# A change to a kernel

A Trainium2 kernel in raw Bass. Each change is traced through the code before it is run; then its result is given, and at the end why.

## The inputs

The reference program's inputs, by name, type and shape:

~~~text
L0_attn_x: float32 [1, 2048, 128]
L0_attn_Wk: float32 [128, 128]
L0_attn_bk: float32 [128]
L0_attn_Wv: float32 [128, 128]
L0_attn_bv: float32 [128]
L0_attn_ln_g: float32 [128]
L0_attn_ln_b: float32 [128]
L0_attn_Wo: float32 [128, 128]
L0_attn_bo: float32 [128]
L0_ffn_Wqkv: float32 [6, 128, 3072]
L0_ffn_q_scale: float32 [6, 64]
L0_ffn_k_scale: float32 [6, 64]
L0_ffn_Wo: float32 [6, 1024, 128]
L0_ffn_ln_g: float32 [6, 128]
L0_ffn_ln_b: float32 [6, 128]
L0_ffn_W1: float32 [6, 128, 682]
L0_ffn_b1: float32 [6, 682]
L0_ffn_W2: float32 [6, 341, 128]
L0_ffn_b2: float32 [6, 128]
L0_c: float32 [1, 128]
L0_wmod: float32 [128, 768]
~~~

## The kernel

This version passes the check below. Parts that the changes do not touch are left out, as marked.

~~~python
import numpy as np
import concourse.bass as bass
from concourse import mybir
from contextlib import ExitStack
F32 = mybir.dt.float32
BF16 = mybir.dt.bfloat16
I32 = mybir.dt.int32
ALU = mybir.AluOpType
ACT = mybir.ActivationFunctionType
AX = mybir.AxisListType.X
N, D = 2048, 128
P = 128
NT = N // P
LAYERS, H, DH, W = 6, 16, 64, 32
HP = H // 2
NW = P // W
INNER = H * DH
DI = 341
# ... lines 19 to 24 stand in the diff
MASKED = -1e30
RSQRT_MAGIC = 0x5F3759DF
C_ID, C_TRI, C_ONE, C_AVG, C_CEN, C_MASK, C_MASK0 = 0, 128, 256, 384, 512, 640, 704
# ... lines 28 to 34 stand in the diff
A_MOD, A_T1, A_KV, A_CUM, A_T2, A_WO, A_T3, C_T = range(1, 9)
FREE = 1
NEWTON = 3
NORM_LINKS = 1 + 2 + 3 * NEWTON
PERM = [[0, 1, 2, 3], [1, 0, 3, 2], [2, 3, 0, 1], [3, 2, 1, 0]]
SIGN = [[1, 1, 1, 1], [-1, 1, -1, 1], [-1, 1, 1, -1], [-1, -1, 1, 1]]
def program(nc, x_d, cst_d, row_d, c_d, wmod_d, wkv_d, woa_d, tab_d, scl_d, wqkv_d, wo_d, w1_d, w2_d, prm_d,
            out_d):
    ctx = ExitStack()
    with ctx:
        def sb(name, shape, dt=F32):
            return ctx.enter_context(nc.sbuf_tensor(name, shape, dt))
        def sem(name):
            return ctx.enter_context(nc.semaphore(name))
        cst = sb("cst", [P, C_END])
# ... lines 50 to 54 left out
        xT = sb("xT", [P, 1 + N])
        wbuf = sb("wbuf", [P, 3 * INNER])
        wo = sb("wo", [P, HP, D])
        w1 = sb("w1", [P, 2 * DI])
        w2 = sb("w2", [P, 3, D])
        prm = sb("prm", [P, LAYERS, L_END])
        pl = sb("pl", [P, L_END])
# ... lines 62 to 64 left out
        xs = sb("xs", [P, P])
        sq = sb("sq", [P, 2 * INNER])
        tr = sb("tr", [P, 4, 2, 512])
        t1, t2 = (tr[:, 2 * j:2 * j + 2, :, :].rearrange("p a b n -> p (a b n)") for j in range(2))
        u = sb("u", [P, 2 * INNER])
        ss = sb("ss", [P, 2 * H])
        rn = sb("rn", [P, 2 * H])
        ra = sb("ra", [P, 2 * H])
        vs = sb("vs", [P, 2, HP * DH])
        vf = sb("vf", [P, 2, NW, HP * DH])
        qT = sb("qT", [P, HP, P])
        kT = sb("kT", [P, 2, HP, W + P])
        pr = sb("pr", [P, H, 2 * W])
        mx = sb("mx", [P, H])
        rs = sb("rs", [P, H])
        ri = sb("ri", [P, H])
        pT = sb("pT", [P, HP, P])
# ... lines 82 to 90 stand in the diff
        ps = ctx.enter_context(nc.psum_tensor("ps", [P, 8, 512], F32))
        v_scr = nc.dram_tensor("v_scratch", [W + N, 2 * HP * DH], F32, kind="Internal").ap()
        in_x, in_cst, in_vec, in_wa = sem("in_x"), sem("in_cst"), sem("in_vec"), sem("in_wa")
        in_tab, in_prm, zero_row = sem("in_tab"), sem("in_prm"), sem("zero_row")
        in_wqkv, in_wo, in_w12 = sem("in_wqkv"), sem("in_wo"), sem("in_w12")
        cleared, tabs_ready, masks_ready = sem("cleared"), sem("tabs_ready"), sem("masks_ready")
        a_dve, a_act, a_pe = sem("a_dve"), sem("a_act"), sem("a_pe")
        xs_ready, proj_done, v_evac = sem("xs_ready"), sem("proj_done"), sem("v_evac")
        v_stored, v_frames = sem("v_stored"), sem("v_frames")
        squared, rotated, added, sq_summed, link = sem("squared"), sem("rotated"), sem("added"), sem("sq_summed"), sem("link")
        q_normed, k_normed, q_trans, k_trans = sem("q_normed"), sem("k_normed"), sem("q_trans"), sem("k_trans")
        q_evac, k_evac, k_carried = sem("q_evac"), sem("k_evac"), sem("k_carried")
        scored, max_ready, shifted, exp_done = sem("scored"), sem("max_ready"), sem("shifted"), sem("exp_done")
        sum_ready, rsum_ready = sem("sum_ready"), sem("rsum_ready")
# ... lines 105 to 120 stand in the diff
            for s in (v_evac, k_normed, v_frames, av_done, y_done, proj_done, k_trans, scored, rotated, v_stored, sq_summed,
                      f_ag, f_y, shifted, x_added, o_normed, added, p_trans, o_trans, f_x):
                sp.sem_inc(s, FREE)
            sp.dma_start(x1[:, :, :], x_d.rearrange("(t p) d -> p t d", p=P)).then_inc(in_x, 16)
            sp.dma_start(cst[:, :], cst_d).then_inc(in_cst, 16)
            sp.dma_start(st[:, 0:1], c_d).then_inc(in_vec, 16)
            sp.dma_start(wo[:, 0:6, :], wmod_d.rearrange("p (a d) -> p a d", d=D)).then_inc(in_vec, 16)
            sp.dma_start(row[:, :], row_d.partition_broadcast(P)).then_inc(in_vec, 16)
            sp.dma_start(w1[:, 0:256], wkv_d).then_inc(in_wa, 16)
            sp.dma_start(w1[:, 256:384], woa_d).then_inc(in_wa, 16)
            sp.dma_start(scl[:, :, :], scl_d.partition_broadcast(P)).then_inc(in_tab, 16)
            sp.dma_start(tab[:, :, :], tab_d.rearrange("(t p) c -> p t c", p=P)).then_inc(in_tab, 16)
            sp.dma_start(prm[:, :, :], prm_d).then_inc(in_prm, 16)
            sp.wait_ge(cleared, 1)
# ... lines 135 to 162 stand in the diff
            sp.wait_ge(v_stored, LAYERS * NT * 16 + FREE)
            sp.wait_ge(v_frames, LAYERS * NT * 64 + FREE)
        @block.gpsimd
        def _(pool):
            pool.memset(vf[:, :, :, :], 0.0).then_inc(cleared, 1)
            pool.memset(kT[:, :, :, :], 0.0).then_inc(cleared, 1)
            pool.memset(xT[:, 0:1], 0.0).then_inc(cleared, 1)
            pool.wait_ge(in_cst, 16)
            pool.tensor_copy(identb[:, :], ident).then_inc(masks_ready, 1)
            for m, c in enumerate((C_MASK, C_MASK0)):
                pool.tensor_copy(maskb[:, m, :, :], cst[:, c:c + 2 * W].unsqueeze(1).broadcast_to([P, 8, 2 * W])).then_inc(masks_ready, 1)
            def finish_qk(g):
                pool.wait_ge(k_trans, g * 2 + FREE)
                uh = u[:, :].rearrange("p (j c h d) -> p j c h d", j=2, c=2, d=DH)
                th = tr[:, :, :, :].rearrange("p (j c) s (h d) -> p j c s h d", j=2, d=DH)
                for j in range(2):
                    pool.wait_ge(rotated, g * 4 + 2 * j + 2 + FREE)
                    for x in range(2):
                        lo, hi = slice(32 * x, 32 * x + 32), slice(32 - 32 * x, 64 - 32 * x)
                        pool.tensor_tensor(uh[:, j, :, :, lo], th[:, j, :, 0, :, lo], th[:, j, :, 1, :, hi], ALU.add).then_inc(added, 1)
                pool.wait_ge(link, g * NORM_LINKS + NORM_LINKS)
                for j, done in enumerate((q_normed, k_normed)):
                    pool.wait_ge(added, g * 4 + 2 * j + 2 + FREE)
# ... lines 186 to 199 stand in the diff
            def did(ins, sem_=a_act):
                step[0] += 1
                ins.then_inc(sem_, 1)
                return step[0]
            act.wait_ge(in_vec, 48)
            assert did(act.activation(st[:, 1:2], st[:, 0:1], ACT.Exp, scale=-1.0)) == AA_EXPC
            act.wait_ge(a_dve, AD_XC1)
            assert did(act.activation(tok(t2), tok(t1), ACT.Square)) == AA_SQ1
            act.wait_ge(a_pe, A_T1)
            assert did(act.activation(u[:, 0:N], ps[:, 0:4, :].rearrange("p b n -> p (b n)"), ACT.Copy)) == AA_HT
            act.wait_ge(a_dve, AD_KV)
            assert did(act.activation(sq[:, 0:N], t1[:, 0:N], ACT.Square)) == AA_KSQ
            act.wait_ge(a_pe, A_CUM)
# ... lines 213 to 222 left out
            def evac_v(g):
                act.wait_ge(v_stored, g * 16 + FREE)
                for a in range(2):
                    act.wait_ge(proj_done, g * 6 + a + 5 + FREE)
                    act.activation(vs[:, a, :], ps[:, V_BANK[a], :], ACT.Copy).then_inc(v_evac, 1)
            def squares(g, chunks):
                act.wait_ge(sq_summed, g + FREE)
                for c in chunks:
                    act.wait_ge(proj_done, g * 6 + c + 1 + FREE)
                    act.activation(sq[:, c * 512:c * 512 + 512], ps[:, QK_BANK[c], :], ACT.Square).then_inc(squared, 1)
            def probabilities(g):
                act.wait_ge(shifted, g + 1 + FREE)
                act.activation(pr[:, :, :], pr[:, :, :], ACT.Exp, scale=8.0).then_inc(exp_done, 1)
            def evac_p(g):
                act.wait_ge(av_done, g + FREE)
                for b in range(2):
                    act.wait_ge(p_trans, g * 2 + b + 1 + FREE)
                    act.activation(pT[:, 4 * b:4 * b + 4, :], bank(2 + b), ACT.Copy).then_inc(p_evac, 1)
            def evac_q(g):
                act.wait_ge(scored, g + FREE)
                act.activation(kT[:, :, :, 0:W], kT[:, :, :, P:P + W], ACT.Copy, scale=cst[:, C_KS:C_KS + 1]).then_inc(k_carried, 1)
                for b in range(2):
                    act.wait_ge(q_trans, g * 2 + b + 1)
                    act.activation(qT[:, 4 * b:4 * b + 4, :], bank(2 + b), ACT.Copy).then_inc(q_evac, 1)
            def evac_k(g, b):
                act.wait_ge(k_carried, g + 1)
                act.wait_ge(k_trans, g * 2 + b + 1 + FREE)
                for a in range(2):
                    r = slice(DH * a, DH * a + DH)
                    act.activation(kT[r, a, 4 * b:4 * b + 4, W:W + P], bank(b)[r], ACT.Copy).then_inc(k_evac, 1)
            def evac_o(g):
                act.wait_ge(y_done, g + FREE)
                for b in range(2):
                    act.wait_ge(o_trans, g * 2 + b + 1 + FREE)
# ... lines 257 to 269 stand in the diff
                    probabilities(g)
                    squares(g + 2, (2, 3))
                    evac_v(g + 2)
                    evac_p(g)
                    evac_q(g + 1)
# ... lines 275 to 308 stand in the diff
            def did(ins):
                step[0] += 1
                ins.then_inc(a_pe, 1)
                return step[0]
            def tile(b, t):
                return ps[:, b + t // 4, (t % 4) * P:(t % 4) * P + P]
            pe.wait_ge(a_dve, AD_SILU)
            for j in range(2):
                mm = pe.matmul(ps[:, 6 + j, 0:384], st2[:, 0:P], wo[:, 3 * j:3 * j + 3, :], start=True, stop=True)
            assert did(mm) == A_MOD
            pe.wait_ge(a_dve, AD_H)
            for t in range(NT):
                mm = pe.transpose(tile(0, t), tok(sq)[:, t, :], ident)
# ... lines 322 to 325 left out
            for t in range(NT):
                mm = pe.matmul(ps[:, t // 2, (t % 2) * 256:(t % 2) * 256 + 256], u[:, t * P:t * P + P], w1[:, 0:256], start=True, stop=True)
            assert did(mm) == A_KV
            pe.wait_ge(a_dve, AD_PRE)
            for t in range(NT):
                mm = pe.matmul(tile(0, t), cst[:, C_TRI:C_TRI + P], tok(u)[:, t, :], start=True, stop=(t == 0))
                if t:
                    mm = pe.matmul(tile(0, t), cst[:, C_ONE:C_ONE + P], pre[:, t, :], start=False, stop=True)
            assert did(mm) == A_CUM
            pe.wait_ge(a_dve, AD_N)
            for t in range(NT):
                mm = pe.transpose(tile(4, t), tok(u)[:, t, :], ident)
            assert did(mm) == A_T2
            pe.wait_ge(a_act, AA_NT)
            for t in range(NT):
                mm = pe.matmul(tile(0, t), t1[:, t * P:t * P + P], w1[:, 256:384], start=True, stop=True)
            assert did(mm) == A_WO
            pe.wait_ge(a_dve, AD_H2)
# ... lines 344 to 359 stand in the diff
                    mm = pe.transpose(ps[:, bk, j * P:j * P + P], src[:, (4 * b + j) * P:(4 * b + j + 1) * P], ident)
                mm.then_inc(done, 1)
            def transpose_qk(g, projected):
                pe.wait_ge(q_normed, g + 1)
                pe.wait_ge(v_evac, projected * 2 + FREE)
                for b in range(2):
                    transpose4(2 + b, u[:, 0:INNER], b, q_trans)
                pe.wait_ge(k_normed, g + 1 + FREE)
                pe.wait_ge(rotated, projected * 4 - 2 + FREE)
                for b in range(2):
                    transpose4(b, u[:, INNER:2 * INNER], b, k_trans)
            def scores(g, m):
                pe.wait_ge(k_evac, g * 4 + 4)
                pe.wait_ge(q_evac, g * 2 + 2)
                pe.wait_ge(shifted, g + FREE)
                for b in range(2):
                    bk = ps[:, 4 + b, :]
# ... lines 377 to 384 left out
            def transpose_p(g, projected):
                pe.wait_ge(exp_done, g + 1)
                pf = pr[:, :, :].rearrange("p h n -> p (h n)")
                for b in range(2):
                    pe.wait_ge(v_evac, projected * 2 - 1 + b + FREE)
                    transpose4(2 + b, pf, b, p_trans)
            def values(g, projected):
                pe.wait_ge(v_frames, g * 64 + 64 + FREE)
                pe.wait_ge(o_normed, g + FREE)
                for b in range(2):
                    pe.wait_ge(rotated, projected * 4 - 1 + b + FREE)
                    pe.wait_ge(p_evac, g * 2 + 1 + b)
                    for j in range(4):
                        hp = 4 * b + j
                        for w in range(NW):
                            last = pe.matmul(ps[W * w:W * w + W, 6 + b, j * P:j * P + P],
                                             pT[:, hp, W * w:W * w + W], vf[:, :, w, hp * DH:hp * DH + DH],
                                             start=True, stop=True)
                last.then_inc(av_done, 1)
            def transpose_o(g, transposed):
                pe.wait_ge(o_normed, g + 1 + FREE)
                for b in range(2):
                    pe.wait_ge(q_evac, transposed * 2 - 1 + b)
                    transpose4(2 + b, o, b, o_trans)
            def project_o(g, transposed):
                pe.wait_ge(k_evac, transposed * 4 - 2)
                pe.wait_ge(x_added, g + FREE)
                for k in range(HP):
# ... lines 413 to 483 stand in the diff
            assert did(mm) == C_T
        @block.vector
        def _(v):
            step = [0]
            def did(ins):
                step[0] += 1
                ins.then_inc(a_dve, 1)
                v.wait_ge(a_dve, step[0])
                return step[0]
            def rsqrt(y, s, a):
                yield lambda: v.tensor_scalar(a.bitcast(I32), s.bitcast(I32), 1, None, ALU.arith_shift_right)
                yield lambda: v.tensor_scalar(y.bitcast(I32), a.bitcast(I32), -1.0, float(RSQRT_MAGIC), ALU.mult, ALU.add)
                for _ in range(NEWTON):
                    yield lambda: v.scalar_tensor_tensor(a, y, -0.5, y, ALU.mult, ALU.mult)
                    yield lambda: v.tensor_tensor(a, a, s, ALU.mult)
                    yield lambda: v.scalar_tensor_tensor(y, a, 1.5, y, ALU.add, ALU.mult)
            def centre(dst, src):
                do = did
                do(v.tensor_reduce(st[:, 0:NT], src, AX, ALU.add))
                do(v.tensor_scalar(st[:, 0:NT], st[:, 0:NT], -1.0 / D, None, ALU.mult))
                return do(v.tensor_tensor(dst, src, st[:, 0:NT].unsqueeze(2).broadcast_to([P, NT, D]), ALU.add))
# ... lines 505 to 587 left out
            def stage(t, g):
                v.wait_ge(proj_done, g * 6 + FREE)
                v.tensor_scalar(xs[0:64, :], xT[0:64, bass.ds(t * P + 1, P)], 1.0, None, ALU.mult).then_inc(xs_ready, 1)
                v.tensor_scalar(xs[64:P, :], xT[64:P, bass.ds(t * P, P)], 1.0, None, ALU.mult).then_inc(xs_ready, 1)
# ... lines 592 to 599 left out
            def sum_squares(g):
                v.wait_ge(squared, g * 4 + 4)
                v.tensor_reduce(ss[:, :], sq[:, :].rearrange("p (h d) -> p h d", d=DH), AX, ALU.add).then_inc(sq_summed, 1)
            def inv_norms(g):
                v.wait_ge(sq_summed, g + 1 + FREE)
                v.wait_ge(k_normed, g + FREE)
                v.tensor_scalar(ss[:, :], ss[:, :], NORM_GUARD, None, ALU.max).then_inc(link, 1)
                for n, newton in enumerate(rsqrt(rn[:, :], ss[:, :], ra[:, :])):
                    v.wait_ge(link, g * NORM_LINKS + n + 1)
                    newton().then_inc(link, 1)
            def shift_by_max(g):
                v.wait_ge(scored, g + 1 + FREE)
                v.wait_ge(p_trans, g * 2 + FREE)
                s = ps[:, 4:6, :].rearrange("p b (h n) -> p (b h) n", n=2 * W)
                v.tensor_reduce(mx[:, :], s, AX, ALU.max).then_inc(max_ready, 1)
                v.wait_ge(max_ready, g + 1)
                v.tensor_tensor(pr[:, :, :], s, mx[:, :].unsqueeze(2).broadcast_to([P, H, 2 * W]), ALU.subtract).then_inc(shifted, 1)
            def inv_sums(g):
                v.wait_ge(exp_done, g + 1)
                v.tensor_reduce(rs[:, :], pr[:, :, :], AX, ALU.add).then_inc(sum_ready, 1)
                v.wait_ge(sum_ready, g + 1)
                v.reciprocal(ri[:, :], rs[:, :]).then_inc(rsum_ready, 1)
            def output(g):
                v.wait_ge(rsum_ready, g + 1)
                v.wait_ge(av_done, g + 1 + FREE)
                v.wait_ge(o_trans, g * 2 + FREE)
                a = ps[:, 6:8, :].rearrange("p b (h n) -> p (b h) n", n=DH)
                v.tensor_tensor(o.rearrange("p (h n) -> p h n", n=DH), a,
                                ri[:, :].unsqueeze(2).broadcast_to([P, H, DH]), ALU.mult).then_inc(o_normed, 1)
            def add_x(t, g):
                v.wait_ge(y_done, g + 1 + FREE)
                xt = xT[:, bass.ds(t * P + 1, P)]
# ... lines 632 to 648 stand in the diff
                    shift_by_max(g)
                    rotate(t + 2, g + 2)
                    inv_sums(g)
                    output(g)
# ... lines 653 to 696 stand in the diff
            n = did(v.tensor_tensor(x1[:, :, :], x1[:, :, :], tok(t1), ALU.add))
            assert n == C_OUT, n
def rotary_tables():
    f = np.float32
    half = np.arange(0, DH, 2, dtype=f)
    inv_freq = (f(1) / np.power(f(10000), half / f(DH))).astype(f)
    pos = np.arange(N, dtype=f)
    freqs = (pos[:, None] * inv_freq[None, :]).astype(f).astype(np.float64)
    base = ((half + f(0.4 * DH)) / f(1.4 * DH)).astype(np.float64)
    scale = base[None, :] ** ((np.arange(N) % P - P // 2) / (W // 2))[:, None]
# ... lines 707 to 736 left out
    qs, ks = a["L0_ffn_q_scale"], a["L0_ffn_k_scale"]
    w2 = np.zeros((LAYERS, 3 * P, D), f)
# ... lines 739 to 767 left out
~~~

## The check

Each version is built for the chip and then run in the instruction-level simulator with its race detector on. The run must end, and the outputs must be finite and agree with the reference within bounds. A version can fail by a data race, a semaphore race, a deadlock, NaN or inf, wrong values, a read of memory that it has not written, or a refusal by the build. The simulator fills memory that was never written with NaN and refuses most reads of bytes that still belong to an earlier tile. The race detector takes semaphore waits and drains, with what follows from them, as order. Queue order serves between TensorE's matmuls and transposes, except in the row-tile case below; on another engine it does not order a compute instruction's write after an earlier compute instruction's read, whatever the distance. It also counts as data races, when nothing orders them, two engines on one PSUM bank and 32-partition quadrant, reads included; two matmuls from different row tiles of one tiling mode into one bank and quadrant; and two Pool instructions in which different Q7 cores both read or both write the same 16 partitions, the cores being counted from each operand's start partition. A wait on an engine's compute instruction covers its earlier compute instructions. Most reads of SBUF or PSUM bytes last written under another tensor's name are refused, padding included.

## Change 1, to the kernel above

~~~diff
--- before.py
+++ after.py
@@ -19,6 +19,7 @@
 CH = 512
 NC_ = N // CH
 NQ = N * D // (P * 4)
+PARTS = [(0, NT - CH // P), (NT - CH // P, NT)]
 KT = [128, 128, DI - 256]
 LN_EPS = 1e-5
 NORM_GUARD = 1e-24
@@ -28,7 +29,9 @@
 C_KS, C_RSQ, C_EPS, C_END = 768, 769, 785, 786
 R_BKV, R_G, R_B, R_BO, R_END = 0, 256, 384, 512, 640
 L_G, L_B, L_B2, L_BA, L_BG, L_END = 0, 1, 2, 3, 6, 9
-GATE_BANK, A_BANK = [0, 1, 2], [3, 4, 5]
+GATE_BANK, A_BANK, Y_BANK = 4, 5, 3
+CENTRE_BANK, STD_BANK, STAT_BANK = [1, 4, 5, 1], [4, 6, 7, 2], 1
+STAT_ROW, STAT_BIAS = 128, 16
 QK_BANK, V_BANK = [0, 1, 6, 7], [2, 3]
 AD_SILU, AD_MOD, AD_XC1, AD_H, AD_KV, AD_PRE, AD_XC2, AD_N, AD_XC3, AD_H2, C_OUT = 4, 18, 21, 37, 40, 97, 129, 145, 152, 168, 170
 AA_EXPC, AA_SQ1, AA_HT, AA_KSQ, AA_MEM, AA_SQ2, AA_NT, AA_SQ3, A_XT = range(1, 10)
@@ -82,9 +85,12 @@
         od = sb("od", [P, 2 * INNER])
         o = od[:, 0:INNER]
         oT = od[:, INNER:2 * INNER].rearrange("p (k n) -> p k n", n=P)
-        st = sb("st", [P, 512])
-        st2 = sb("st2", [P, 512])
-        st3 = sb("st3", [P, 512])
+        fg = sb("fg", [P, 3, CH])
+        st, st2, st3 = (fg[:, j, :] for j in range(3))
+        fxn = sb("fxn", [P, NC_, CH])
+        fvar, frs, fra = (sb(n, [P, NT]) for n in ("fvar", "frs", "fra"))
+        frow = sb("frow", [P, 2, P])
+        b1 = sb("b1", [P, 2, 3])
         tok = lambda b: b[:, 0:N].rearrange("p (t d) -> p t d", d=D)
         h_keep = od[:, :]
         pre = xT[:, 1:1 + N].rearrange("p (t d) -> p t d", d=D)
@@ -105,16 +111,15 @@
         p_trans, p_evac, av_done, o_normed = sem("p_trans"), sem("p_evac"), sem("av_done"), sem("o_normed")
         o_trans, o_evac, y_done, x_added = sem("o_trans"), sem("o_evac"), sem("y_done"), sem("x_added")
         f_xs, f_cen, f_sq, f_var, f_cp = sem("f_xs"), sem("f_cen"), sem("f_sq"), sem("f_var"), sem("f_cp")
-        f_std, f_rstd, f_xn, f_aff, f_prm = sem("f_std"), sem("f_rstd"), sem("f_xn"), sem("f_aff"), sem("f_prm")
+        f_link, f_bsum, f_bias, f_rows, f_rowcopy = sem("f_link"), sem("f_bsum"), sem("f_bias"), sem("f_rows"), sem("f_rowcopy")
+        f_std, f_bc, f_xn, f_prm = sem("f_std"), sem("f_bc"), sem("f_xn"), sem("f_prm")
         f_gate, f_a, f_gelu, f_ag, f_y, f_x = sem("f_gate"), sem("f_a"), sem("f_gelu"), sem("f_ag"), sem("f_y"), sem("f_x")
         out_done = sem("out_done")
         ident = cst[:, C_ID:C_ID + P]
         block = ctx.enter_context(nc.Block())
         fxs = sq[:, 0:N].rearrange("p (c n) -> p c n", n=CH)
         fsq = t1[:, 0:N].rearrange("p (c n) -> p c n", n=CH)
-        fxc = t2[:, 0:N].rearrange("p (c n) -> p c n", n=CH)
-        fg = u[:, 0:3 * CH].rearrange("p (k n) -> p k n", n=CH)
-        avg = cst[:, C_AVG:C_AVG + P]
+        avg = cst[:, C_AVG:C_AVG + 1]
         cen = cst[:, C_CEN:C_CEN + P]
         @block.sync
         def _(sp):
@@ -135,28 +140,41 @@
             sp.dma_start(v_scr[0:W, :], vf[0:W, 0, 0:2, :].rearrange("p w n -> p (w n)")).then_inc(zero_row, 16)
             sp.wait_ge(zero_row, 16)
             sp.wait_ge(a_pe, A_MOD)
-            with sp.Fori(0, LAYERS) as L:
-                rows, n_proj, n_y, n_xs = (sp.snap(x) for x in (L * P, L * (6 * NT) + FREE, L * NT + FREE, L * (2 * NT) + 2))
+            snap = lambda x: x if isinstance(x, int) else sp.snap(x)
+            def load_attention(L):
+                rows, n_proj, n_y = (snap(x) for x in (L * P, L * (6 * NT) + FREE, L * NT + FREE))
                 sp.wait_ge(proj_done, n_proj)
                 sp.dma_start(wbuf[:, :], wqkv_d[bass.ds(rows, P), :]).then_inc(in_wqkv, 16)
                 sp.wait_ge(y_done, n_y)
                 sp.dma_start(wo[:, :, :], wo_d[bass.ds(rows, P), :].rearrange("p (k d) -> p k d", d=D)).then_inc(in_wo, 16)
-                sp.wait_ge(xs_ready, n_xs)
+            def load_ffn(L):
+                rows, n_f = snap(L * P), snap(L * NC_ + FREE)
+                sp.wait_ge(f_y, n_f)
                 sp.dma_start(w1[:, :], w1_d[bass.ds(rows, P), :]).then_inc(in_w12, 16)
                 sp.dma_start(w2[:, :, :], w2_d[bass.ds(rows, P), :].rearrange("p (k d) -> p k d", d=D)).then_inc(in_w12, 16)
-                with sp.Fori(0, NT) as t:
-                    g = L * NT + t
-                    even, odd, n_v, n_fr, n_st, n_av = (sp.snap(x) for x in (t * P, t * P + W, g * 2 + 2 + FREE, g * 64 + FREE, g * 16 + 16 + FREE, g + FREE))
-                    sp.wait_ge(v_frames, n_fr)
-                    sp.wait_ge(v_evac, n_v)
-                    sp.dma_start(v_scr[bass.ds(odd, P), :], vs[:, :, :].rearrange("p a n -> p (a n)")).then_inc(v_stored, 16)
-                    sp.wait_ge(av_done, n_av)
-                    sp.wait_ge(v_stored, n_st)
-                    for a in range(2):
-                        for w, first in enumerate((even, odd)):
-                            src = v_scr[bass.ds(first, P), a * HP * DH:(a + 1) * HP * DH]
-                            sp.dma_start(vf[DH * a:DH * a + DH, a, w:NW:2, :],
-                                         src.rearrange("(w p) n -> p w n", p=2 * W)).then_inc(v_frames, 16)
+            def move_v(t, g):
+                even, odd, n_v, n_fr, n_st, n_av = (snap(x) for x in (t * P, t * P + W, g * 2 + 2 + FREE, g * 64 + FREE, g * 16 + 16 + FREE, g + FREE))
+                sp.wait_ge(v_frames, n_fr)
+                sp.wait_ge(v_evac, n_v)
+                sp.dma_start(v_scr[bass.ds(odd, P), :], vs[:, :, :].rearrange("p a n -> p (a n)")).then_inc(v_stored, 16)
+                sp.wait_ge(av_done, n_av)
+                sp.wait_ge(v_stored, n_st)
+                for a in range(2):
+                    for w, first in enumerate((even, odd)):
+                        src = v_scr[bass.ds(first, P), a * HP * DH:(a + 1) * HP * DH]
+                        sp.dma_start(vf[DH * a:DH * a + DH, a, w:NW:2, :],
+                                     src.rearrange("(w p) n -> p w n", p=2 * W)).then_inc(v_frames, 16)
+            load_attention(0)
+            sp.wait_ge(a_pe, A_WO)
+            def layer(L):
+                move_v(0, L * NT)
+                load_ffn(L)
+                with sp.Fori(1, NT) as t:
+                    move_v(t, L * NT + t)
+            with sp.Fori(0, LAYERS - 1) as L:
+                layer(L)
+                load_attention(L + 1)
+            layer(LAYERS - 1)
             sp.wait_ge(a_dve, C_OUT)
             sp.dma_start(out_d.rearrange("(t p) d -> p t d", p=P), x1[:, :, :]).then_inc(out_done, 16)
             sp.wait_ge(out_done, 16)
@@ -186,14 +204,19 @@
                     x = u[:, j * INNER:(j + 1) * INNER].rearrange("p (h d) -> p h d", d=DH)
                     pool.tensor_tensor(x, x, rn[:, j * H:(j + 1) * H].unsqueeze(2).broadcast_to([P, H, DH]), ALU.mult).then_inc(done, 1)
             pool.wait_ge(in_tab, 32)
-            with pool.Fori(0, LAYERS) as L:
+            def first_tiles(L):
                 pool.wait_ge(rotated, L * (4 * NT) + FREE)
                 pool.tensor_tensor(tabl[:, :, :], tab[:, :, :],
                                    scl[:, bass.ds(L, 1), :].broadcast_to([P, NT, 4 * DH]), ALU.mult).then_inc(tabs_ready, 1)
                 finish_qk(L * NT)
                 finish_qk(L * NT + 1)
-                with pool.Fori(0, NT - 2) as t:
-                    finish_qk(L * NT + t + 2)
+            first_tiles(0)
+            with pool.Fori(0, LAYERS - 1) as L:
+                with pool.Fori(2, NT) as t:
+                    finish_qk(L * NT + t)
+                first_tiles(L + 1)
+            with pool.Fori(2, NT) as t:
+                finish_qk((LAYERS - 1) * NT + t)
         @block.scalar
         def _(act):
             step = [0]
@@ -257,13 +280,20 @@
                     act.activation(oT[:, 4 * b:4 * b + 4, :], bank(2 + b), ACT.Copy).then_inc(o_evac, 1)
             def bank(b):
                 return ps[:, b, :].rearrange("p (a n) -> p a n", n=P)
-            with act.Fori(0, LAYERS) as L:
-                for t in range(2):
-                    squares(L * NT + t, range(4))
-                    evac_v(L * NT + t)
-                evac_q(L * NT)
-                evac_k(L * NT, 0)
-                evac_k(L * NT, 1)
+            def centred(L, c):
+                act.wait_ge(f_cen, L * NC_ + c + 1)
+                act.wait_ge(f_prm, L + 1)
+                act.activation(fxn[:, c, :], ps[:, CENTRE_BANK[c], :], ACT.Copy, scale=pl[:, L_G:L_G + 1]).then_inc(f_cp, 1)
+                act.activation(fsq[:, c, :], ps[:, CENTRE_BANK[c], :], ACT.Square).then_inc(f_sq, 1)
+            def gates(L, c):
+                act.wait_ge(f_bias, L * 2 + 2)
+                act.wait_ge(f_ag, L * (3 * NC_) + 3 * c + FREE)
+                act.wait_ge(f_y, L * NC_ + c + FREE)
+                for k in range(3):
+                    act.wait_ge(f_gate, L * (3 * NC_) + 3 * c + k + 1)
+                    act.activation(fg[0:KT[k], k, :], ps[0:KT[k], GATE_BANK, :], ACT.Gelu,
+                                   bias=b1[0:KT[k], 1, k:k + 1]).then_inc(f_gelu, 1)
+            def layer(L, more):
                 with act.Fori(0, NT - 2) as t:
                     g = L * NT + t
                     squares(g + 2, (0, 1))
@@ -275,34 +305,44 @@
                     evac_k(g + 1, 0)
                     evac_o(g)
                     evac_k(g + 1, 1)
-                for t in (NT - 2, NT - 1):
-                    g = L * NT + t
-                    probabilities(g)
-                    evac_p(g)
-                    if t < NT - 1:
-                        evac_q(g + 1)
-                        evac_k(g + 1, 0)
-                    evac_o(g)
-                    if t < NT - 1:
-                        evac_k(g + 1, 1)
-                def square(c):
-                    act.wait_ge(f_cen, L * NC_ + c + 1)
-                    act.activation(fsq[:, c, :], ps[:, c % 2, :], ACT.Square).then_inc(f_sq, 1)
-                def deviation(c):
-                    act.wait_ge(f_var, L * NC_ + c + 1)
-                    act.activation(fsq[:, c, :], ps[:, 2 + c % 2, :], ACT.Sqrt, bias=cst[:, C_EPS:C_EPS + 1]).then_inc(f_std, 1)
-                square(0)
-                for c in range(NC_):
-                    if c + 1 < NC_:
-                        square(c + 1)
-                    deviation(c)
-                for c in range(NC_):
-                    act.wait_ge(f_ag, L * (3 * NC_) + 3 * c + FREE)
-                    act.wait_ge(f_y, L * NC_ + c + FREE)
-                    for k in range(3):
-                        act.wait_ge(f_gate, L * (3 * NC_) + 3 * c + k + 1)
-                        act.activation(fg[0:KT[k], k, :], ps[0:KT[k], GATE_BANK[k], :], ACT.Gelu,
-                                       bias=pl[0:KT[k], L_BG + k:L_BG + k + 1]).then_inc(f_gelu, 1)
+                g = L * NT + NT - 1
+                probabilities(g - 1)
+                evac_p(g - 1)
+                evac_q(g)
+                evac_k(g, 0)
+                evac_o(g - 1)
+                evac_k(g, 1)
+                centred(L, 0)
+                probabilities(g)
+                centred(L, 1)
+                evac_p(g)
+                centred(L, 2)
+                evac_o(g)
+                centred(L, 3)
+                n = (L + 1) * NT
+                gates(L, 0)
+                gates(L, 1)
+                if more:
+                    squares(n, range(4))
+                    evac_v(n)
+                gates(L, 2)
+                if more:
+                    squares(n + 1, range(4))
+                    evac_v(n + 1)
+                gates(L, 3)
+                if more:
+                    evac_q(n)
+                    evac_k(n, 0)
+                    evac_k(n, 1)
+            for t in range(2):
+                squares(t, range(4))
+                evac_v(t)
+            evac_q(0)
+            evac_k(0, 0)
+            evac_k(0, 1)
+            with act.Fori(0, LAYERS - 1) as L:
+                layer(L, True)
+            layer(LAYERS - 1, False)
         @block.tensor
         def _(pe):
             step = [0]
@@ -344,16 +384,19 @@
             for t in range(NT):
                 mm = pe.transpose(tile(4, t), tok(t1)[:, t, :], ident)
             assert did(mm) == A_T3
-            def project(g, before):
-                pe.wait_ge(xs_ready, g * 2 + 2)
-                pe.wait_ge(x_added, before + FREE)
-                pe.wait_ge(rotated, g * 4 + FREE)
-                for c, bk in enumerate(QK_BANK + V_BANK):
+            def project(g, before, chunks, ffn_x):
+                if 0 in chunks:
+                    pe.wait_ge(xs_ready, g * 2 + 2)
+                    pe.wait_ge(x_added, before + FREE)
+                    pe.wait_ge(rotated, g * 4 + FREE)
+                for c in chunks:
                     if c == 2:
                         pe.wait_ge(o_normed, before + FREE)
                     if c == 4:
                         pe.wait_ge(v_evac, g * 2 + FREE)
-                    pe.matmul(ps[:, bk, :], xs[:, :], wbuf[:, c * 512:c * 512 + 512],
+                    if c == 5:
+                        pe.wait_ge(f_x, ffn_x + FREE)
+                    pe.matmul(ps[:, (QK_BANK + V_BANK)[c], :], xs[:, :], wbuf[:, c * 512:c * 512 + 512],
                               start=True, stop=True).then_inc(proj_done, 1)
             def transpose4(bk, src, b, done):
                 for j in range(4):
@@ -413,71 +456,131 @@
                     pe.wait_ge(o_evac, g * 2 + 1 + k // 4)
                     mm = pe.matmul(ps[:, 0, 0:P], wo[:, k, :], oT[:, k, :], start=(k == 0), stop=(k == HP - 1))
                 mm.then_inc(y_done, 1)
-            pe.wait_ge(masks_ready, 3)
-            with pe.Fori(0, LAYERS) as L:
-                pe.wait_ge(in_wqkv, L * 16 + 16)
-                pe.wait_ge(in_wo, L * 16 + 16)
-                project(L * NT, L * NT)
-                project(L * NT + 1, L * NT)
-                transpose_qk(L * NT, L * NT + 2)
-                scores(L * NT, 1)
+            def centre(L, c):
+                f = L * NC_ + c
+                pe.wait_ge(f_xs, f * 2 + 2)
+                pe.matmul(ps[:, CENTRE_BANK[c], :], cen, fxs[:, c, :], start=True, stop=True).then_inc(f_cen, 1)
+            def variance(L, c):
+                f = L * NC_ + c
+                pe.wait_ge(f_cp, f + 1)
+                pe.wait_ge(f_sq, f + 1)
+                for j in range(CH // P):
+                    t = 4 * c + j
+                    mm = pe.matmul(ps[:, STAT_BANK, t:t + 1], fsq[:, c, j * P:j * P + P], avg, start=True, stop=True)
+                mm.then_inc(f_var, 1)
+            def bias(L):
+                pe.wait_ge(in_w12, L * 32 + 32)
+                pe.wait_ge(f_prm, L + 1)
+                for h in range(2):
+                    for k in range(3):
+                        i, c0 = STAT_BIAS + 3 * h + k, DI * h + P * k
+                        mm = pe.matmul(ps[0:KT[k], STAT_BANK, i:i + 1], w1[:, c0:c0 + KT[k]], pl[:, L_B:L_B + 1], start=True, stop=True)
+                mm.then_inc(f_bsum, 1)
+            def std_rows(L, part):
+                lo, hi = PARTS[part]
+                pe.wait_ge(f_std, L * 2 + part + 1)
+                pe.transpose(ps[0:hi - lo, STAT_BANK, STAT_ROW:STAT_ROW + P], frs[:, lo:hi], ident).then_inc(f_rows, 1)
+            def std_everywhere(L, c):
+                part = int(c == NC_ - 1)
+                lo, hi = PARTS[part]
+                pe.wait_ge(f_rowcopy, L * 2 + part + 1)
+                for j in range(CH // P):
+                    t = 4 * c + j - lo
+                    mm = pe.matmul(ps[:, STD_BANK[c], j * P:j * P + P], ident[0:hi - lo, t:t + 1].broadcast_to([hi - lo, P]),
+                                   frow[0:hi - lo, part, :], start=True, stop=True)
+                mm.then_inc(f_bc, 1)
+            def gate_and_a(L, c, ks=range(3)):
+                f = L * NC_ + c
+                pe.wait_ge(f_xn, f + 1)
+                for k in ks:
+                    i = L * (3 * NC_) + 3 * c + k
+                    pe.wait_ge(f_gelu, i)
+                    pe.matmul(ps[0:KT[k], GATE_BANK, :], w1[:, DI + P * k:DI + P * k + KT[k]], fxn[:, c, :],
+                              start=True, stop=True).then_inc(f_gate, 1)
+                    pe.wait_ge(f_ag, i + FREE)
+                    pe.matmul(ps[0:KT[k], A_BANK, :], w1[:, P * k:P * k + KT[k]], fxn[:, c, :],
+                              start=True, stop=True).then_inc(f_a, 1)
+            def ffn_out(L, c):
+                pe.wait_ge(f_x, L * NC_ + c + FREE)
+                for k in range(3):
+                    pe.wait_ge(f_ag, L * (3 * NC_) + 3 * c + k + 1 + FREE)
+                    mm = pe.matmul(ps[:, Y_BANK, :], w2[0:KT[k], k, :], fg[0:KT[k], k, :], start=(k == 0), stop=(k == 2))
+                mm.then_inc(f_y, 1)
+            def layer(L, more):
                 with pe.Fori(0, NT - 2) as t:
                     g = L * NT + t
-                    project(g + 2, g)
+                    project(g + 2, g, range(6), L * NC_)
                     transpose_p(g, g + 3)
                     values(g, g + 3)
                     transpose_qk(g + 1, g + 3)
                     transpose_o(g, g + 2)
                     project_o(g, g + 2)
                     scores(g + 1, 0)
-                for t in (NT - 2, NT - 1):
-                    g, end = L * NT + t, L * NT + NT
-                    transpose_p(g, end)
-                    values(g, end)
-                    if t < NT - 1:
-                        transpose_qk(g + 1, end)
-                    transpose_o(g, end)
-                    project_o(g, end)
-                    if t < NT - 1:
-                        scores(g + 1, 0)
-                def centre(c):
-                    f = L * NC_ + c
-                    pe.wait_ge(f_xs, f * 2 + 2)
-                    if c >= 2:
-                        pe.wait_ge(f_cp, f - 1)
-                    pe.matmul(ps[:, c % 2, :], cen, fxs[:, c, :], start=True, stop=True).then_inc(f_cen, 1)
-                def variance(c):
-                    f = L * NC_ + c
-                    pe.wait_ge(f_sq, f + 1)
-                    if c >= 2:
-                        pe.wait_ge(f_std, f - 1)
-                    pe.matmul(ps[:, 2 + c % 2, :], avg, fsq[:, c, :], start=True, stop=True).then_inc(f_var, 1)
-                centre(0)
-                for c in range(NC_):
-                    if c + 1 < NC_:
-                        centre(c + 1)
-                    variance(c)
-                pe.wait_ge(f_cp, L * NC_ + NC_)
-                pe.wait_ge(f_std, L * NC_ + NC_)
-                pe.wait_ge(in_w12, L * 32 + 32)
-                for c in range(NC_):
-                    f = L * NC_ + c
-                    pe.wait_ge(f_aff, f + 1)
-                    for k in range(3):
-                        if c:
-                            pe.wait_ge(f_gelu, L * (3 * NC_) + 3 * c - 2 + k)
-                        pe.matmul(ps[0:KT[k], GATE_BANK[k], :], w1[:, DI + 128 * k:DI + 128 * k + KT[k]], fxs[:, c, :],
-                                  start=True, stop=True).then_inc(f_gate, 1)
-                        if c:
-                            pe.wait_ge(f_ag, L * (3 * NC_) + 3 * c - 2 + k + FREE)
-                        pe.matmul(ps[0:KT[k], A_BANK[k], :], w1[:, 128 * k:128 * k + KT[k]], fxs[:, c, :],
-                                  start=True, stop=True).then_inc(f_a, 1)
-                    if c >= 2:
-                        pe.wait_ge(f_x, f - 1 + FREE)
-                    for k in range(3):
-                        pe.wait_ge(f_ag, L * (3 * NC_) + 3 * c + k + 1 + FREE)
-                        mm = pe.matmul(ps[:, 6 + c % 2, :], w2[0:KT[k], k, :], fg[0:KT[k], k, :], start=(k == 0), stop=(k == 2))
-                    mm.then_inc(f_y, 1)
+                end = L * NT + NT
+                g = L * NT + NT - 1
+                transpose_p(g - 1, end)
+                values(g - 1, end)
+                transpose_qk(g, end)
+                transpose_o(g - 1, end)
+                project_o(g - 1, end)
+                scores(g, 0)
+                centre(L, 0)
+                pe.wait_ge(shifted, g + 1 + FREE)
+                centre(L, 1)
+                centre(L, 2)
+                transpose_p(g, end)
+                for c in range(NC_ - 1):
+                    variance(L, c)
+                bias(L)
+                values(g, end)
+                transpose_o(g, end)
+                std_rows(L, 0)
+                project_o(g, end)
+                std_everywhere(L, 0)
+                centre(L, NC_ - 1)
+                n = (L + 1) * NT
+                gate_and_a(L, 0, (0,))
+                std_everywhere(L, 1)
+                gate_and_a(L, 0, (1,))
+                std_everywhere(L, 2)
+                gate_and_a(L, 0, (2,))
+                variance(L, NC_ - 1)
+                ffn_out(L, 0)
+                std_rows(L, 1)
+                gate_and_a(L, 1, (0,))
+                std_everywhere(L, NC_ - 1)
+                gate_and_a(L, 1, (1, 2))
+                if more:
+                    pe.wait_ge(in_wqkv, L * 16 + 32)
+                    project(n, n, range(4), 0)
+                ffn_out(L, 1)
+                if more:
+                    project(n, n, (4, 5), L * NC_ + 2)
+                gate_and_a(L, 2)
+                if more:
+                    project(n + 1, n, range(4), 0)
+                    pe.wait_ge(v_evac, n * 2 + 2 + FREE)
+                ffn_out(L, 2)
+                if more:
+                    project(n + 1, n, (4, 5), L * NC_ + 3)
+                gate_and_a(L, 3)
+                if more:
+                    transpose_qk(n, n + 2)
+                    pe.wait_ge(q_evac, n * 2 + 2)
+                ffn_out(L, 3)
+                if more:
+                    pe.wait_ge(in_wo, L * 16 + 32)
+                    scores(n, 1)
+            pe.wait_ge(masks_ready, 3)
+            pe.wait_ge(in_wqkv, 16)
+            pe.wait_ge(in_wo, 16)
+            project(0, 0, range(6), 0)
+            project(1, 0, range(6), 0)
+            transpose_qk(0, 2)
+            scores(0, 1)
+            with pe.Fori(0, LAYERS - 1) as L:
+                layer(L, True)
+            layer(LAYERS - 1, False)
             pe.wait_ge(f_x, LAYERS * NC_ + FREE)
             for t in range(NT):
                 mm = pe.transpose(tile(0, t), xT[:, 1 + t * P:1 + t * P + P], ident)
@@ -632,17 +735,49 @@
                 v.tensor_tensor(xt, ps[:, 0, 0:P], xt, ALU.add).then_inc(x_added, 1)
             v.wait_ge(in_prm, 16)
             v.wait_ge(a_act, A_XT)
-            with v.Fori(0, LAYERS) as L:
+            def shift(L, c):
+                v.wait_ge(sq_summed, L * NT + NT + FREE)
+                v.wait_ge(x_added, L * NT + (c + 1) * (CH // P) + FREE)
+                v.tensor_copy(fxs[0:64, c, :], xT[0:64, 1 + c * CH:1 + c * CH + CH]).then_inc(f_xs, 1)
+                v.tensor_copy(fxs[64:P, c, :], xT[64:P, c * CH:c * CH + CH]).then_inc(f_xs, 1)
+            def inv_deviations(L, part):
+                lo, hi = PARTS[part]
+                n = (L * 2 + part) * NORM_LINKS
+                v.wait_ge(f_var, L * NC_ + (hi * P) // CH)
+                v.tensor_scalar(fvar[:, lo:hi], ps[:, STAT_BANK, lo:hi], 1.0, LN_EPS, ALU.mult, ALU.add).then_inc(f_link, 1)
+                steps = list(rsqrt(frs[:, lo:hi], fvar[:, lo:hi], fra[:, lo:hi]))
+                for i, newton in enumerate(steps):
+                    v.wait_ge(f_link, n + i + 1)
+                    ins = newton().then_inc(f_link if i + 1 < len(steps) else f_std, 1)
+            def copy_rows(L, part):
+                lo, hi = PARTS[part]
+                v.wait_ge(f_rows, L * 2 + part + 1)
+                v.tensor_copy(frow[0:hi - lo, part, :], ps[0:hi - lo, STAT_BANK, STAT_ROW:STAT_ROW + P]).then_inc(f_rowcopy, 1)
+            def biases(L):
+                v.wait_ge(f_bsum, L + 1)
+                own, more = pl[:, L_BA:L_BA + 6].rearrange("p (h k) -> p h k", k=3), ps[:, STAT_BANK, STAT_BIAS:STAT_BIAS + 6].rearrange("p (h k) -> p h k", k=3)
+                v.tensor_tensor(b1[:, :, 0:2], own[:, :, 0:2], more[:, :, 0:2], ALU.add).then_inc(f_bias, 1)
+                v.tensor_tensor(b1[0:KT[2], :, 2:3], own[0:KT[2], :, 2:3], more[0:KT[2], :, 2:3], ALU.add).then_inc(f_bias, 1)
+            def normalise_chunk(L, c):
+                f = L * NC_ + c
+                v.wait_ge(f_bc, f + 1)
+                v.wait_ge(f_cp, f + 1)
+                v.tensor_tensor(fxn[:, c, :], ps[:, STD_BANK[c], :], fxn[:, c, :], ALU.mult).then_inc(f_xn, 1)
+            def gated(L, c, ks=range(3)):
+                v.wait_ge(f_bias, L * 2 + 2)
+                for k in ks:
+                    i = L * (3 * NC_) + 3 * c + k + 1
+                    v.wait_ge(f_a, i)
+                    v.wait_ge(f_gelu, i)
+                    g_ = fg[0:KT[k], k, :]
+                    v.scalar_tensor_tensor(g_, ps[0:KT[k], A_BANK, :], b1[0:KT[k], 0, k:k + 1], g_, ALU.add, ALU.mult).then_inc(f_ag, 1)
+            def ffn_add_x(L, c):
+                v.wait_ge(f_y, L * NC_ + c + 1 + FREE)
+                xt = xT[:, 1 + c * CH:1 + c * CH + CH]
+                v.scalar_tensor_tensor(xt, ps[:, Y_BANK, :], pl[:, L_B2:L_B2 + 1], xt, ALU.add, ALU.add).then_inc(f_x, 1)
+            def layer(L, more):
                 v.wait_ge(f_x, L * NC_ + FREE)
                 v.tensor_copy(pl[:, :], prm[:, bass.ds(L, 1), :].rearrange("p a n -> p (a n)")).then_inc(f_prm, 1)
-                stage(0, L * NT)
-                v.wait_ge(tabs_ready, L + 1)
-                for t in range(2):
-                    if t:
-                        stage(t, L * NT + t)
-                    rotate(t, L * NT + t)
-                    sum_squares(L * NT + t)
-                    inv_norms(L * NT + t)
                 with v.Fori(0, NT - 2) as t:
                     g = L * NT + t
                     stage(t + 2, g + 2)
@@ -653,44 +788,65 @@
                     sum_squares(g + 2)
                     inv_norms(g + 2)
                     add_x(t, g)
-                for t in (NT - 2, NT - 1):
-                    g = L * NT + t
-                    shift_by_max(g)
-                    inv_sums(g)
-                    output(g)
-                    add_x(t, g)
-                v.wait_ge(x_added, L * NT + NT + FREE)
-                for c in range(NC_):
-                    v.tensor_copy(fxs[0:64, c, :], xT[0:64, 1 + c * CH:1 + c * CH + CH]).then_inc(f_xs, 1)
-                    v.tensor_copy(fxs[64:P, c, :], xT[64:P, c * CH:c * CH + CH]).then_inc(f_xs, 1)
-                for c in range(NC_):
-                    f = L * NC_ + c
-                    v.wait_ge(f_sq, f + 1)
-                    v.tensor_copy(fxc[:, c, :], ps[:, c % 2, :]).then_inc(f_cp, 1)
-                def normalise_chunk(c):
-                    f = L * NC_ + c
-                    v.wait_ge(f_std, f + 1)
-                    v.reciprocal(fsq[:, c, :], fsq[:, c, :]).then_inc(f_rstd, 1)
-                    v.wait_ge(f_rstd, f + 1)
-                    v.tensor_tensor(fxs[:, c, :], fxc[:, c, :], fsq[:, c, :], ALU.mult).then_inc(f_xn, 1)
-                    v.wait_ge(f_xn, f + 1)
-                    v.wait_ge(f_prm, L + 1)
-                    v.tensor_scalar(fxs[:, c, :], fxs[:, c, :], pl[:, L_G:L_G + 1], pl[:, L_B:L_B + 1], ALU.mult, ALU.add).then_inc(f_aff, 1)
-                normalise_chunk(0)
-                for c in range(NC_):
-                    f = L * NC_ + c
-                    if c + 1 < NC_:
-                        normalise_chunk(c + 1)
-                    for k in range(3):
-                        i = L * (3 * NC_) + 3 * c + k + 1
-                        v.wait_ge(f_a, i)
-                        v.wait_ge(f_gelu, i)
-                        g_ = fg[0:KT[k], k, :]
-                        v.scalar_tensor_tensor(g_, ps[0:KT[k], A_BANK[k], :], pl[0:KT[k], L_BA + k:L_BA + k + 1], g_,
-                                               ALU.add, ALU.mult).then_inc(f_ag, 1)
-                    v.wait_ge(f_y, f + 1 + FREE)
-                    xt = xT[:, 1 + c * CH:1 + c * CH + CH]
-                    v.scalar_tensor_tensor(xt, ps[:, 6 + c % 2, :], pl[:, L_B2:L_B2 + 1], xt, ALU.add, ALU.add).then_inc(f_x, 1)
+                g = L * NT + NT - 1
+                shift_by_max(g - 1)
+                for c in range(NC_ - 1):
+                    shift(L, c)
+                inv_sums(g - 1)
+                output(g - 1)
+                add_x(NT - 2, g - 1)
+                shift_by_max(g)
+                inv_sums(g)
+                inv_deviations(L, 0)
+                v.wait_ge(f_prm, L + 1)
+                biases(L)
+                output(g)
+                copy_rows(L, 0)
+                add_x(NT - 1, g)
+                shift(L, NC_ - 1)
+                n = (L + 1) * NT
+                normalise_chunk(L, 0)
+                gated(L, 0, (0,))
+                normalise_chunk(L, 1)
+                gated(L, 0, (1,))
+                normalise_chunk(L, 2)
+                gated(L, 0, (2,))
+                inv_deviations(L, 1)
+                ffn_add_x(L, 0)
+                copy_rows(L, 1)
+                if more:
+                    v.wait_ge(f_x, L * NC_ + 1 + FREE)
+                    stage(0, n)
+                    v.wait_ge(tabs_ready, L + 2)
+                gated(L, 1, (0,))
+                normalise_chunk(L, 3)
+                gated(L, 1, (1, 2))
+                if more:
+                    rotate(0, n)
+                ffn_add_x(L, 1)
+                if more:
+                    sum_squares(n)
+                    inv_norms(n)
+                    stage(1, n + 1)
+                gated(L, 2)
+                if more:
+                    rotate(1, n + 1)
+                ffn_add_x(L, 2)
+                gated(L, 3)
+                if more:
+                    sum_squares(n + 1)
+                    inv_norms(n + 1)
+                ffn_add_x(L, 3)
+            for t in range(2):
+                stage(t, t)
+                if not t:
+                    v.wait_ge(tabs_ready, 1)
+                rotate(t, t)
+                sum_squares(t)
+                inv_norms(t)
+            with v.Fori(0, LAYERS - 1) as L:
+                layer(L, True)
+            layer(LAYERS - 1, False)
             v.wait_ge(a_pe, C_T)
             y = ps[:, 0:4, :].rearrange("p b (t d) -> p (b t) d", d=D)
             did(v.tensor_tensor(tok(t1), y, over_tiles(gb), ALU.mult))
~~~

### Trace

1. The diff, hunk by hunk.
 - Constants: `PARTS` = [(0,12),(12,16)]. Banks: GATE 4, A 5, Y 3, CENTRE [1,4,5,1], STD [4,6,7,2], STAT 1.
 - Buffers: st/st2/st3 become slices of `fg`. New are `fxn`, `fvar`, `frs`, `fra`, `frow` and `b1`. `fxc` is gone, and `avg` is now one column.
 - Semaphores: f_rstd and f_aff are removed. f_link, f_bsum, f_bias, f_rows, f_rowcopy and f_bc are added.
 - SP: weight loads are split into `load_attention`/`load_ffn`, and tile 0 is peeled.
 - Pool: `first_tiles` of the next layer is moved into the previous trip.
 - ACT: `centred`, `gates` and a new layer tail.
 - PE: `project` is split by chunk; centre and variance are rewritten; bias/std_rows/std_everywhere/gate_and_a/ffn_out are new; a new tail.
 - DVE: shift, inv_deviations, copy_rows, biases, gated and ffn_add_x are new and normalise_chunk is rewritten, with a new layer order.

2. Space. `fg` takes 3*512*4 = 6144 bytes, the same as the three tensors it replaces. `fxn` adds 8192 bytes, `frow` 1024, and the rest about 216. Some tensor lines are left out, so no exact total can be formed. The growth is about 9.2 KiB.

3. Do the slices of `fg` collide with startup use? The startup reads of st2 feed A_MOD, and `gates` runs only after attention. At the end DVE waits `a_pe` C_T, which PE gives after all of its `ffn_out` reads. The name is one tensor, so nothing is read under another name. Closed.

4. Aliases of `sq` and `tr`. Is `fxs` (in `sq`) written while sums still read it? `v.wait_ge(sq_summed, L * NT + NT + FREE)` orders that. The next layer's `squares(n)` waits proj_done, and PE issues that project after every `centre`, so the centre reads are covered. `fsq` lies in `tr`. ACT reaches `centred(L, 0)` after evac_k(g, 1), whose k_trans follows Pool's last finish_qk. The next `rotate(0, n)` comes after inv_deviations(L, 1) waited f_var 4, so PE has finished with `fsq`. Closed.

5. Does `shift` see the right x? For c=2 it waits x_added L*16+12+FREE, which is tiles 0..11. For c=3 it waits 16+FREE, after add_x(NT-1). `ffn_add_x(L, 2)` overwrites column 1536, which shift(3) reads on partitions 64..127. It waits f_y from PE, and PE waited f_xs for centre 3 before that. Closed.

6. Operands. `variance` gives [128,1] columns at t = 4c+j, with `avg` as a one-column moving operand. `std_rows(L, 0)` transposes frs[:, 0:12] into rows 0..11 at columns 128..255. `std_everywhere` selects row t through a zero-step stationary column ident[0:12, t:t+1], giving frow[t] on all partitions. `biases` reads columns 16..21 with h*3+k indexing and takes the third pair on 85 partitions only, exactly what PE wrote. No unwritten row is read.

7. Banks at the tail, g = 15, L = 0. `centre(L, 0)` writes bank 1. Its last reader is evac_k(g, 1), and `scores(g, 0)` waited k_evac g*4+4. Centres 1 and 2 write banks 4 and 5 after `pe.wait_ge(shifted, g + 1 + FREE)`. variance(0) reuses bank 1 after f_cp 1 and f_sq 1, so ACT's reads are over. These close.

8. Bank 1 between `variance(L, 2)` and `bias(L)`. DVE does `v.wait_ge(f_var, 3)`, then reads `ps[:, STAT_BANK, lo:hi]`. PE, after incrementing f_var to 3, goes to `bias`, which waits only in_w12 and f_prm. Both were met independently of this DVE read. Is there any order between DVE's read of columns 0..11 and PE's writes to columns 16..21? No printed wait gives one. The Trainium skill's PSUM page says two engines on one bank and quadrant collide even at disjoint columns. This stands as an unordered pair on one bank.

9. Later uses of bank 1. `std_rows(L, 0)` comes after `transpose_o(g)`, which waits o_normed from `output(g)`, issued after `biases`. A wait covers the engine's earlier instructions, so the bias read is over. centre(3) waits f_xs 8, issued after `copy_rows(L, 0)`. `project(n)` writes bank 1 after std_everywhere(3) waited f_rowcopy 2. These close.

10. Counts of `f_link`. `rsqrt` yields 2 + 3*NEWTON = 11 steps. `NORM_LINKS = 1 + 2 + 3 * NEWTON` = 12. In `inv_norms` the first instruction and all 11 steps increment `link`, which is 12 per call and agrees with the base g*12. In `inv_deviations` the first tensor_scalar gives 1, and the steps use `then_inc(f_link if i + 1 < len(steps) else f_std, 1)`: ten go to f_link and the eleventh to f_std. One call therefore gives 11.

11. Running it for L = 0, part 0. n = 0. After the tensor_scalar f_link = 1. Steps i = 0..10 wait 1..11, and each value is there: before i = 10 the count is 1+10 = 11. f_std becomes 1. The call ends with f_link = 11.

12. Part 1. `n = (L * 2 + part) * NORM_LINKS` = 12. `v.wait_ge(f_var, 4)` is met by variance(L, 3). The tensor_scalar raises f_link to 12. The first step then does `v.wait_ge(f_link, n + i + 1)` = 13. Can anything else raise it? f_link is a new semaphore, so unchanged left-out lines cannot name it. It is not in SP's `sem_inc` list, and `inv_deviations` is its only user. DVE waits on itself for a thirteenth increment that only its own next instruction could give. It blocks for ever.

13. Does execution get that far? DVE needs gated(L, 0) to finish. PE issues gate_and_a(0) in pieces with std_everywhere 1 and 2 between, matching DVE's normalise/gated order, and ACT's gates(L, 0) needs f_bias 2. GATE bank 4 for k = 0 follows f_xn 1, whose DVE read of bank 4 is over. variance(3) needs centred(3), which ACT does before gates. Nothing stalls earlier, so part 1 is reached in layer 0. PE then stands at std_rows(L, 1) on f_std 2, ACT and SP stand behind it, and no output appears.

14. Remaining places. `load_attention(L+1)` waits y_done and proj_done of the whole layer, and `first_tiles(L+1)` waits rotated. `load_ffn` waits f_y L*4+FREE. None shows a shortage.

15. Weighing. Two faults stand. The bank 1 pair of step 8 comes earlier in program order, and a detector that stops at the access would report it. Its overlap in time depends on how the engines run. The f_link shortage of one increment per call is arithmetic and stops DVE on every schedule in layer 0, so the run cannot end. The forecast is a hang, with a bank race as the main alternative.

Verdict before the run: it deadlocks (chance of passing: 2 in 100).

### Result

The version failed with a data race.

~~~text
PsumBankConflict: PSUM bank conflict (core 0): DVE READ(ps) and the earlier PE WRITE(ps) both use PSUM bank 1, partitions 0-31, and nothing orders them: the earlier instruction is PE instruction #1878 and engine DVE is only synchronized with PE instructions through #1872.
Prior Instruction I-1725 :  PE Matmult out=[dt.float32@ps_set+533:[[4096, 85], [1, 1]]] in=[dt.float32@pl_set+1:[[9, 128], [1, 1]], dt.float32@w1_set+597:[[682, 128], [1, 85]]] start_tensor_calc=True stop_tensor_calc=True tile_size=(128, 128) tile_position=(0, 0)  update:S[f_bsum]++1
Current Instruction I-3324 : DVE TensorScalarPtr wait:S[f_var]>=R[DVE_tmp_3321] out=[dt.float32@fvar_set:[[16, 128], [1, 12]]] in=[dt.float32@ps_set+512:[[4096, 128], [1, 12]], 1, 0.00001] op0=AluOpType.mult reverse0=False op1=AluOpType.add reverse1=False apply_transpose=False is_tensor_scalar_addr=False is_scalar_tensor_tensor=False is_tensor_tensor_scan=False negate_second_output=False  update:S[f_link]++1
~~~

## Trying a fix

Step 8 found it: the DVE read at ps+512, 12 columns, meets `bias`'s last matmul, PE #1878 at ps+533, while DVE is synchronized through #1872, six matmuls short. DVE must wait for `f_bsum`. Steps 10 to 12's `f_link` base is mended too: eleven per call.

~~~diff
--- before.py
+++ after.py
@@ -743,6 +743,7 @@
             def inv_deviations(L, part):
                 lo, hi = PARTS[part]
-                n = (L * 2 + part) * NORM_LINKS
+                n = (L * 2 + part) * (NORM_LINKS - 1)
                 v.wait_ge(f_var, L * NC_ + (hi * P) // CH)
+                v.wait_ge(f_bsum, L + 1)
                 v.tensor_scalar(fvar[:, lo:hi], ps[:, STAT_BANK, lo:hi], 1.0, LN_EPS, ALU.mult, ALU.add).then_inc(f_link, 1)
                 steps = list(rsqrt(frs[:, lo:hi], fvar[:, lo:hi], fra[:, lo:hi]))
~~~

`bias` needs only `in_w12` and `f_prm`, neither behind this DVE read, so the added wait closes no cycle. PE's next write to bank 1, `std_rows`, stays behind `f_std` and `o_normed`. With base 11, part 1 waits 12 to 22 and finds each value. The remaining risk is a fault in the never-reached tail, where chunks of the next layer's `project` interleave with the feed-forward work; the left-out lines of `rotate` matter there. A pass is more likely than not. Chance of passing: 84 in 100.

The patched version passed the check.

The run confirms the wait and the base 11 only as one hunk; neither was tested alone, nor was the version run on a chip. The patch cures the fault. "DVE must wait for `f_bsum`" is too strong: PE could instead wait for `f_std` at L * 2 + 1 before `bias`. The choice gives up overlap of DVE's part 0 chain with the bias matmuls. In part 1 the added wait is already met.

## Why change 1 failed

The rule is the check's own: two engines on one PSUM bank and 32-partition quadrant race unless waits order them, disjoint columns included. Before the change no bias matmul existed: the biases came straight from `pl`. The variances went to banks 2 and 3, and a bank's next variance matmul waited for `f_std`.

The second fault has its own rule: the base of a counted wait must grow, from one base to the next, by exactly what is added to its counter in between, here by one call. `NORM_LINKS` fits `inv_norms`, whose last step also raises its counter; `inv_deviations` gives its last step to `f_std`.

The Trainium skill's PSUM page says a TensorE write meeting a VectorE read on one bank and quadrant raises PSUM_COLLISION and that the colliding read mostly returns wrong data, so a run on a chip would be spoiled whenever the two overlap (not run).

The trace in hindsight. Step 8 found the exact pair; step 15 ranked it wrongly. It said "Its overlap in time depends on how the engines run" and put the hang first. The check asks only whether waits order the two accesses, and none does, whichever runs first, so the race is certain too. The bias matmuls and the part 0 read each stand before `variance(L, NC_ - 1)` and `inv_deviations(L, 1)` in their engine's code, and part 1 cannot start without the former. The race is therefore met first.

Steps 10 to 12 are right: one call gives 11 f_link increments against a stride of 12, so DVE would hang in layer 0 with only the race mended (not run).

To carry over. When small results of different matmul groups are packed into one PSUM bank, check that each VectorE or ScalarE access to it is ordered against every TensorE write to that bank and quadrant, not only against writes to the same columns. Rank an unordered pair by where it stands in the program, not by whether the engines would overlap.
